# First version of the whole embedding, attention and ternary-FFN layer, hand-scheduled with explicit semaphores over five engines

A Trainium2 kernel in raw Bass, reviewed for correctness before it was run.

## The reference

~~~python
import numpy as np
import jax
import jax.numpy as jnp
def _softmax(x, axis=-1):
    return jax.nn.softmax(x, axis=axis)
def _gelu(x):
    return jax.nn.gelu(x, approximate=True)
def _silu(x):
    return jax.nn.silu(x)
def _sigmoid(x):
    return jax.nn.sigmoid(x)
def _layernorm(x, axis=-1, eps=1e-05):
    m = jnp.mean(x, axis=axis, keepdims=True)
    v = jnp.var(x, axis=axis, keepdims=True)
    return (x - m) / jnp.sqrt(v + eps)
def _scatter_add(tgt, idx, src, axis=0):
    return tgt.at[idx].add(src)
def _segment_sum(src, seg, n):
    return jax.ops.segment_sum(src, seg, n)
kernel_name = 'mk_lm_tower_d1_tok_ids1024_r4_bceca1'
def setup_inputs(seed: int=0):
    np.random.seed(seed)
    _w = jnp.asarray
    def _rec_inputs():
        import jax
        import jax.numpy as jnp
        _rk = jax.random.key(seed)
        x = jax.random.randint(jax.random.fold_in(_rk, 1), (16, 256), 0, 12564, jnp.int32)
        return x
    x = _rec_inputs()
    def _L0_tok_setup():
        import jax, jax.numpy as jnp
        import numpy as np
        VOCAB = 50257
        HIDDEN = 256
        key = jax.random.key(seed)
        k1, k2, k3 = jax.random.split(key, 3)
        seq = jax.random.randint(k1, (8, 1024), 0, VOCAB, dtype=jnp.int64 if jax.config.jax_enable_x64 else jnp.int32)
        bound = 1.0 / np.sqrt(VOCAB)
        W = jax.random.uniform(k2, (HIDDEN, VOCAB), jnp.float32, -bound, bound)
        b = jax.random.uniform(k3, (HIDDEN,), jnp.float32, -bound, bound)
        return {'seq': seq, 'W': W, 'b': b}
    _L0_tok_all = _L0_tok_setup()
    _L0_tok_in = {k: v for k, v in _L0_tok_all.items() if k in ('W', 'b')}
    del _L0_tok_all
    def _L0_attn_setup():
        import jax, jax.numpy as jnp
        import numpy as np
        NUM_HEADS = 16
        key = jax.random.key(seed)
        k1, k2, k3 = jax.random.split(key, 3)
        S, B, E = (512, 4, 256)
        std = float(np.sqrt(2.0 / (E + E)))
        query = jax.random.normal(k1, (S, B, E), dtype=jnp.float32)
        in_proj_weight = jax.random.normal(k2, (3 * E, E), dtype=jnp.float32) * std
        in_proj_bias = jnp.zeros((3 * E,), dtype=jnp.float32)
        out_proj_weight = jax.random.normal(k3, (E, E), dtype=jnp.float32) * std
        out_proj_bias = jnp.zeros((E,), dtype=jnp.float32)
        return {'query': query, 'in_proj_weight': in_proj_weight, 'in_proj_bias': in_proj_bias, 'out_proj_weight': out_proj_weight, 'out_proj_bias': out_proj_bias}
    _L0_attn_all = _L0_attn_setup()
    _L0_attn_in = {k: v for k, v in _L0_attn_all.items() if k in ('in_proj_weight', 'in_proj_bias', 'out_proj_weight', 'out_proj_bias')}
    del _L0_attn_all
    def _L0_ffn_setup():
        import jax, jax.numpy as jnp
        import numpy as np
        EMB = 256
        FF = 4 * EMB
        def _ternary(w):
            scale = jnp.maximum(jnp.mean(jnp.abs(w)), 1e-08)
            w_t = jnp.clip(jnp.round(w / scale), -1.0, 1.0)
            return w + jax.lax.stop_gradient(w_t - w)
        key = jax.random.key(seed)
        kx, k1, k2, kb1, kb2 = jax.random.split(key, 5)
        x = jax.random.normal(kx, (4, 512, EMB), dtype=jnp.float32)
        lim1 = 1.0 / np.sqrt(EMB)
        lim2 = 1.0 / np.sqrt(FF)
        W1 = jax.random.uniform(k1, (FF, EMB), jnp.float32, -lim1, lim1)
        b1 = jax.random.uniform(kb1, (FF,), jnp.float32, -lim1, lim1)
        W2 = jax.random.uniform(k2, (EMB, FF), jnp.float32, -lim2, lim2)
        b2 = jax.random.uniform(kb2, (EMB,), jnp.float32, -lim2, lim2)
        return {'x': x, 'W1': W1, 'b1': b1, 'W2': W2, 'b2': b2}
    _L0_ffn_all = _L0_ffn_setup()
    _L0_ffn_in = {k: v for k, v in _L0_ffn_all.items() if k in ('W1', 'b1', 'W2', 'b2')}
    del _L0_ffn_all
    return {'x': x, 'L0_tok_W': _L0_tok_in['W'], 'L0_tok_b': _L0_tok_in['b'], 'L0_attn_in_proj_weight': _L0_attn_in['in_proj_weight'], 'L0_attn_in_proj_bias': _L0_attn_in['in_proj_bias'], 'L0_attn_out_proj_weight': _L0_attn_in['out_proj_weight'], 'L0_attn_out_proj_bias': _L0_attn_in['out_proj_bias'], 'L0_ffn_W1': _L0_ffn_in['W1'], 'L0_ffn_b1': _L0_ffn_in['b1'], 'L0_ffn_W2': _L0_ffn_in['W2'], 'L0_ffn_b2': _L0_ffn_in['b2']}
def reference(x, L0_tok_W, L0_tok_b, L0_attn_in_proj_weight, L0_attn_in_proj_bias, L0_attn_out_proj_weight, L0_attn_out_proj_bias, L0_ffn_W1, L0_ffn_b1, L0_ffn_W2, L0_ffn_b2):
    import jax
    import jax.numpy as jnp
    def _L0_tok_ref(seq, W, b):
        import jax, jax.numpy as jnp
        import numpy as np
        VOCAB = 50257
        HIDDEN = 256
        out = jnp.take(W, seq, axis=1)
        out = jnp.moveaxis(out, 0, -1) + b
        return out
    def _L0_attn_ref(query, in_proj_weight, in_proj_bias, out_proj_weight, out_proj_bias):
        import jax, jax.numpy as jnp
        import numpy as np
        NUM_HEADS = 16
        S, B, E = query.shape
        H = NUM_HEADS
        hd = E // H
        scale = hd ** (-0.5)
        lin = jnp.einsum('sbe,fe->sbf', query, in_proj_weight) + in_proj_bias
        lin = lin.reshape(S, B * H, 3, hd)
        q = lin[:, :, 0, :]
        k = lin[:, :, 1, :]
        v = lin[:, :, 2, :]
        scores = jnp.einsum('sbd,tbd->bst', q, k) * scale
        attn = jax.nn.softmax(scores.astype(jnp.float32), axis=-1).astype(scores.dtype)
        ctx = jnp.einsum('bst,tbd->sbd', attn, v).reshape(S, B, E)
        out = jnp.einsum('sbe,fe->sbf', ctx, out_proj_weight) + out_proj_bias
        return out
    def _L0_ffn_ref(x, W1, b1, W2, b2):
        import jax, jax.numpy as jnp
        import numpy as np
        EMB = 256
        FF = 4 * EMB
        def _ternary(w):
            scale = jnp.maximum(jnp.mean(jnp.abs(w)), 1e-08)
            w_t = jnp.clip(jnp.round(w / scale), -1.0, 1.0)
            return w + jax.lax.stop_gradient(w_t - w)
        h = jnp.einsum('bsd,fd->bsf', x, _ternary(W1)) + b1
        h = jax.nn.gelu(h, approximate=False)
        out = jnp.einsum('bsf,df->bsd', h, _ternary(W2)) + b2
        return out
    h = _L0_tok_ref(x, L0_tok_W, L0_tok_b)
    h = h + _L0_attn_ref(_layernorm(h, axis=-1), L0_attn_in_proj_weight, L0_attn_in_proj_bias, L0_attn_out_proj_weight, L0_attn_out_proj_bias)
    h = h + _L0_ffn_ref(_layernorm(h, axis=-1), L0_ffn_W1, L0_ffn_b1, L0_ffn_W2, L0_ffn_b2)
    return h
_drawn_inputs = setup_inputs
def setup_inputs(seed=0):
    import zlib
    import numpy as np
    out = dict(_drawn_inputs(seed))
    spreads = {'L0_attn_in_proj_bias': (0.0, 0.1), 'L0_attn_out_proj_bias': (0.0, 0.1)}
    factors = {'L0_ffn_b1': 22.512, 'L0_ffn_b2': 64.0}
    for name, (base, spread) in spreads.items():
        noise = np.random.default_rng([zlib.crc32(name.encode()), seed]).standard_normal(out[name].shape)
        drawn = base * np.exp(spread * noise) if base else spread * noise
        out[name] = jnp.asarray(drawn.astype(out[name].dtype))
    for name, factor in factors.items():
        out[name] = (out[name] * factor).astype(out[name].dtype)
    return out
~~~

## The kernel

A first version; none has passed the check yet.

The kernel gathers 4096 token embeddings, then runs layernorm, 16-head attention over 16-token entries, a second layernorm and a ternary-weight FFN, all resident in SBUF. Attention is a software pipeline over 16 chunks of 256 tokens, with rolled middle trips and peeled ends. Masked 32-key groups and head-masked keys let one matmul cover eight heads. Weights are ternarised on GpSimd beside the attention steps. The FFN uses fp16 high and low parts so that 16-bit matmuls keep near-fp32 accuracy.

~~~python
import numpy as np
import concourse.bass as bass
from concourse import mybir
from contextlib import ExitStack
F32 = mybir.dt.float32
F16 = mybir.dt.float16
BF16 = mybir.dt.bfloat16
I32 = mybir.dt.int32
ALU = mybir.AluOpType
ACT = mybir.ActivationFunctionType
X = mybir.AxisListType.X
P = 128
S, B, E = 16, 256, 256
NH, HD = 16, 16
FF = 4 * E
VOCAB = 50257
KT = E // P
T = 2
CT = T * P
TOK = S * B
NC = TOK // CT
G = P // 32
HG = P // HD
HQ = 4
SW = NH * 32
FB = FF // P
BT = 4
NB = TOK // (BT * P)
SCALE = HD ** -0.5
EPS = 1e-5
FAR = -1e30
COL_BQ, COL_BK, COL_BV, COL_B1, COL_HEAD = 0, 2, 4, 6, 14
N_COLS = COL_HEAD + HG
ROW_TOK, ROW_BO, ROW_B2 = 0, 1, 2
def build(nc, idx, table, rows, cols, wq, wk, wv, wo, w1, w2, ident, mask_l, mask_r, out):
    with ExitStack() as ctx:
        def sb(name, shape, dt=F32):
            return ctx.enter_context(nc.sbuf_tensor(name, shape, dt))
        def pb(name, shape):
            return ctx.enter_context(nc.psum_tensor(name, shape, F32))
        def sem(name):
            return ctx.enter_context(nc.semaphore(name))
        idx_sb = sb("idx_sb", [P, NC * T], I32)
        hid = sb("hid", [P, NC * CT * E // P])
        bias_rows = sb("bias_rows", [P, 3, T * E])
        cols_sb = sb("cols_sb", [P, N_COLS])
        wq_sb = sb("wq_sb", [P, KT, E])
        wk_sb = sb("wk_sb", [P, KT, E])
        wv_sb = sb("wv_sb", [P, KT, E])
        wo_sb = sb("wo_sb", [P, KT, E])
        w1_sb = sb("w1_sb", [P, KT * FF])
        w2_sb = sb("w2_sb", [P, FB * E])
        t1 = sb("t1", [P, KT * FF], BF16)
        t2 = sb("t2", [P, FB * E], BF16)
        id_sb = sb("id_sb", [P, P])
        ml_sb = sb("ml_sb", [2, P])
        mr_sb = sb("mr_sb", [2, SW])
        ml_bf = sb("ml_bf", [2, P], BF16)
        mr_bf = sb("mr_bf", [2, SW], BF16)
        ones = sb("ones", [P, P])
        expo = sb("expo", [P, T])
        part_sum = sb("part_sum", [P, 2, 16])
        abs_sum = sb("abs_sum", [P, 2])
        limit = sb("limit", [P, 2])
        neg_limit = sb("neg_limit", [P, 2])
        above = sb("above", [P, 2, P])
        below = sb("below", [P, 2, P])
        stats1 = sb("stats1", [P, T, 6])
        stats2 = sb("stats2", [P, T, 6])
        mom1 = sb("mom1", [P, T, 2])
        mom2 = sb("mom2", [P, T, 2])
        var1 = sb("var1", [P, T])
        var2 = sb("var2", [P, T])
        rstd1 = sb("rstd1", [P, T])
        rstd2 = sb("rstd2", [P, T])
        n1 = sb("n1", [P, T, E])
        n2 = sb("n2", [P, T, E])
        n1_t = sb("n1_t", [P, KT, CT])
        q_t = sb("q_t", [P, KT, CT])
        k_t = sb("k_t", [P, KT, CT])
        k_x = sb("k_x", [P, KT, HG, CT])
        v_x = sb("v_x", [P, T, G, HQ, NH // HQ * HD])
        row_max = sb("row_max", [P, T, NH])
        shifted = sb("shifted", [P, T, SW])
        prob = sb("prob", [P, T, SW])
        row_sum = sb("row_sum", [P, T * NH])
        row_inv = sb("row_inv", [P, T * NH])
        prob_t = sb("prob_t", [P, T, SW])
        ctx_n = sb("ctx_n", [P, T, E])
        ctx_t = sb("ctx_t", [P, KT, CT])
        n2_hi = sb("n2_hi", [P, KT, TOK], F16)
        n2_lo = sb("n2_lo", [P, KT, TOK], F16)
        act = sb("act", [P, 2, BT * P])
        act_hi = sb("act_hi", [P, 2, FB, BT * P], F16)
        act_lo = sb("act_lo", [P, 2, FB, BT * P], F16)
        y = sb("y", [P, 2, BT, E])
        ps = [pb(f"ps{i}", [P, 512]) for i in range(8)]
        ps_scores = ps[0:2]
        ps_nv = ps[2]
        ps_q = ps[3]
        ps_k = ps[4]
        ps_pt = [ps_q, ps_k]
        ps_ctx = ps[5]
        ps_ct = ps[6]
        ps_on = ps[7]
        idx_landed, rows_landed_dma, cols_landed = sem("idx_landed"), sem("rows_dma"), sem("cols_landed")
        wqk_landed, wvo_landed, wff_landed, const_landed = (sem(n) for n in ("wqk", "wvo", "wff", "const"))
        gathered = [sem(f"gathered{c}") for c in range(NC)]
        names = """emb_landed h_biased stats1_done moments1 var1_ready rstd1_ready n1_ready hbo_ready
            nt_done nts_ready q_done qs_ready k_done ks_ready kx_ready v_done vx_ready
            scores_done max_done shift_done exp_done sum_done inv_done pt_done pts_ready ctx_done ctxn_ready
            ct_done cts_ready attn_done h1_ready stats2_done moments2 var2_ready rstd2_ready n2_ready hb2_ready
            n2t_done n2hi_ready n2lo_ready
            zeroed masks_ready abs_part abs_ready abs_total limit_ready neg_limit_ready cmp_done tern_ready
            up_done gelu_done hi_done lo_done down_done y_ready y_stored0 y_stored1"""
        s = {n: sem(n) for n in names.split()}
        (emb_landed, h_biased, stats1_done, moments1, var1_ready, rstd1_ready, n1_ready, hbo_ready,
         nt_done, nts_ready, q_done, qs_ready, k_done, ks_ready, kx_ready, v_done, vx_ready,
         scores_done, max_done, shift_done, exp_done, sum_done, inv_done, pt_done, pts_ready, ctx_done,
         ctxn_ready, ct_done, cts_ready, attn_done, h1_ready, stats2_done, moments2, var2_ready,
         rstd2_ready, n2_ready, hb2_ready, n2t_done, n2hi_ready, n2lo_ready,
         zeroed, masks_ready, abs_part, abs_ready, abs_total, limit_ready, neg_limit_ready, cmp_done,
         tern_ready, up_done, gelu_done, hi_done, lo_done, down_done, y_ready, y_stored0,
         y_stored1) = s.values()
        y_stored = [y_stored0, y_stored1]
        LEAD, LAG = 2, 2
        def live(j):
            return not isinstance(j, int) or 0 <= j < NC
        def upto(j, per=1):
            return per * j + per
        def lone(eng):
            eng.wait_ge(idx_landed, 16)
        def tile(j, t):
            return bass.ds((j * T + t) * E, E)
        def chunk(j):
            return bass.ds(j * (T * E), T * E)
        def steps(eng, step):
            for c in range(-LEAD, LAG):
                step(c)
            with eng.Fori(LAG, NC - LEAD) as c:
                step(c)
            for c in range(NC - LEAD, NC + LAG):
                step(c)
        block = ctx.enter_context(nc.Block())
        @block.sync
        def _(sp):
            sp.dma_start(idx_sb[:], idx).then_inc(idx_landed, 16)
            sp.dma_start(bias_rows[:], rows).then_inc(rows_landed_dma, 16)
            sp.dma_start(wq_sb[:], wq).then_inc(wqk_landed, 16)
            sp.dma_start(wk_sb[:], wk).then_inc(wqk_landed, 16)
            sp.dma_start(wv_sb[:], wv).then_inc(wvo_landed, 16)
            sp.dma_start(wo_sb[:], wo).then_inc(wvo_landed, 16)
            sp.dma_start(w1_sb[:], w1).then_inc(wff_landed, 16)
            sp.dma_start(w2_sb[:], w2).then_inc(wff_landed, 16)
            for c in range(NC):
                sp.wait_ge(gathered[c], 16 * T).then_inc(emb_landed, 1)
            out_v = out.rearrange("(m t p) e -> m p t e", t=BT, p=P)
            def store(i, b, m):
                sp.wait_ge(y_ready, upto(m))
                lone(sp)
                sp.dma_start(out_v[bass.ds(m, 1)].rearrange("o p t e -> p (o t) e"), y[:, b]).then_inc(y_stored[b], 16)
            with sp.Fori(0, NB // 2) as i:
                for b in range(2):
                    store(i, b, 2 * i + b)
            for b in range(2):
                sp.wait_ge(y_stored[b], 16 * (NB // 2))
        @block.gpsimd
        def _(pool):
            pool.wait_ge(idx_landed, 16)
            def gather(c):
                for t in range(T * c, T * c + T):
                    nc.gpsimd.indirect_dma_start(
                        hid[:, t * E:(t + 1) * E], None, table,
                        bass.IndirectOffsetOnAxis(ap=idx_sb[:, t:t + 1], axis=0),
                    ).then_inc(gathered[c], 16)
            def add_row(j, row):
                return nc.gpsimd.tensor_tensor(hid[:, chunk(j)], hid[:, chunk(j)], bias_rows[:, row, :], ALU.add)
            def inverse_deviation(mom, var, rstd, var_ready, rstd_ready, j):
                nc.gpsimd.tensor_scalar(var[:], mom[:, :, 1], EPS, None, ALU.add).then_inc(var_ready, 1)
                pool.wait_ge(var_ready, upto(j))
                lone(pool)
                nc.gpsimd.tensor_tensor(rstd[:], var[:], expo[:], ALU.pow).then_inc(rstd_ready, 1)
            def step(c):
                if live(c + 3):
                    pool.wait_ge(emb_landed, upto(c + 3))
                    lone(pool)
                    add_row(c + 3, ROW_TOK).then_inc(h_biased, 1)
                if live(c + 2):
                    pool.wait_ge(moments1, upto(c + 2))
                    if live(c + 1):
                        pool.wait_ge(n1_ready, upto(c + 1))
                    lone(pool)
                    inverse_deviation(mom1, var1, rstd1, var1_ready, rstd1_ready, c + 2)
                if live(c - 1):
                    pool.wait_ge(moments2, upto(c - 1))
                    if live(c - 2):
                        pool.wait_ge(n2_ready, upto(c - 2))
                    lone(pool)
                    inverse_deviation(mom2, var2, rstd2, var2_ready, rstd2_ready, c - 1)
                if live(c + 2):
                    pool.wait_ge(n1_ready, upto(c + 2))
                    lone(pool)
                    add_row(c + 2, ROW_BO).then_inc(hbo_ready, 1)
                if live(c - 1):
                    pool.wait_ge(n2_ready, upto(c - 1))
                    lone(pool)
                    add_row(c - 1, ROW_B2).then_inc(hb2_ready, 1)
                if live(c):
                    if not isinstance(c, int) or c > 0:
                        pool.wait_ge(tern_ready, upto(c - 1, 2))
                    for w, src in enumerate((w1_sb, w2_sb)):
                        part = src[:, bass.ds(c * P, P)]
                        lone(pool)
                        nc.gpsimd.tensor_scalar(above[:, w, :], part, limit[:, w:w + 1], None, ALU.is_gt)
                        nc.gpsimd.tensor_scalar(below[:, w, :], part, neg_limit[:, w:w + 1], None, ALU.is_lt)\
                            .then_inc(cmp_done, 1)
                    pool.wait_ge(cmp_done, upto(c, 2))
                    lone(pool)
                    for w, dst in enumerate((t1, t2)):
                        nc.gpsimd.tensor_tensor(dst[:, bass.ds(c * P, P)], above[:, w, :], below[:, w, :],
                                                ALU.subtract).then_inc(tern_ready, 1)
            for c in range(3):
                gather(c)
            nc.gpsimd.memset(expo[:], -0.5).then_inc(zeroed, 1)
            pool.wait_ge(zeroed, 1)
            pool.wait_ge(rows_landed_dma, 16)
            pool.wait_ge(emb_landed, 1)
            add_row(0, ROW_TOK).then_inc(h_biased, 1)
            for c in range(-LEAD, 0):
                step(c)
            for c in range(3, 9):
                gather(c)
            pool.wait_ge(neg_limit_ready, 1)
            step(0)
            for c in range(9, NC):
                gather(c)
            step(1)
            with pool.Fori(LAG, NC - 3) as c:
                step(c)
            for c in range(NC - 3, NC + LAG):
                step(c)
        @block.vector
        def _(dve):
            def moments(stats, mom, done):
                for t in range(T):
                    last = nc.vector.bn_aggr(mom[:, t, :], stats[:, t, :])
                last.then_inc(done, 1)
            def normalise(n, mom, rstd, j, ready):
                for t in range(T):
                    last = nc.vector.tensor_scalar(n[:, t, :], hid[:, tile(j, t)], mom[:, t, 0:1],
                                                   rstd[:, t:t + 1], ALU.subtract, ALU.mult)
                last.then_inc(ready, 1)
            def step(c):
                if live(c - 2):
                    dve.wait_ge(n2hi_ready, upto(c - 2))
                    lone(dve)
                    at = bass.ds((c - 2) * CT, CT)
                    nc.vector.tensor_tensor(n2_lo[:, :, at], ps_on[:].rearrange("p (k n) -> p k n", k=KT),
                                            n2_hi[:, :, at], ALU.subtract).then_inc(n2lo_ready, 1)
                if live(c):
                    if live(c - 1):
                        dve.wait_ge(shift_done, upto(c - 1, T))
                    for t in range(T):
                        dve.wait_ge(scores_done, c * T + t + 1)
                        nc.vector.tensor_reduce(row_max[:, t, :], ps_scores[t][:].rearrange("p (h k) -> p h k", k=32),
                                                X, ALU.max).then_inc(max_done, 1)
                    for t in range(T):
                        if live(c - 1):
                            dve.wait_ge(exp_done, (c - 1) * T + t + 1)
                        dve.wait_ge(max_done, c * T + t + 1)
                        nc.vector.tensor_tensor(shifted[:, t, :].rearrange("p (h k) -> p h k", k=32),
                                                ps_scores[t][:].rearrange("p (h k) -> p h k", k=32),
                                                row_max[:, t, :].unsqueeze(2).to_broadcast([P, NH, 32]),
                                                ALU.subtract).then_inc(shift_done, 1)
                if live(c + 2):
                    dve.wait_ge(h_biased, upto(c + 2))
                    if live(c + 1):
                        dve.wait_ge(moments1, upto(c + 1))
                    lone(dve)
                    for t in range(T):
                        last = nc.vector.bn_stats(stats1[:, t, :], hid[:, tile(c + 2, t)])
                    last.then_inc(stats1_done, 1)
                if live(c + 2):
                    dve.wait_ge(stats1_done, upto(c + 2))
                    if live(c + 1):
                        dve.wait_ge(n1_ready, upto(c + 1))
                        dve.wait_ge(rstd1_ready, upto(c + 1))
                    lone(dve)
                    moments(stats1, mom1, moments1)
                if live(c - 1):
                    dve.wait_ge(hbo_ready, upto(c - 1))
                    dve.wait_ge(attn_done, upto(c - 1))
                    lone(dve)
                    nc.vector.tensor_tensor(hid[:, chunk(c - 1)], ps_on[:], hid[:, chunk(c - 1)], ALU.add)\
                        .then_inc(h1_ready, 1)
                if live(c + 1):
                    dve.wait_ge(ks_ready, upto(c + 1))
                    if live(c):
                        dve.wait_ge(scores_done, upto(c, T))
                    lone(dve)
                    for j in range(HG):
                        last = nc.vector.tensor_scalar(k_x[:, :, j, :], k_t[:],
                                                       cols_sb[:, COL_HEAD + j:COL_HEAD + j + 1], None, ALU.mult)
                    last.then_inc(kx_ready, 1)
                if live(c - 1):
                    dve.wait_ge(h1_ready, upto(c - 1))
                    if live(c - 2):
                        dve.wait_ge(moments2, upto(c - 2))
                    lone(dve)
                    for t in range(T):
                        last = nc.vector.bn_stats(stats2[:, t, :], hid[:, tile(c - 1, t)])
                    last.then_inc(stats2_done, 1)
                if live(c):
                    dve.wait_ge(exp_done, upto(c, T))
                    if live(c - 1):
                        dve.wait_ge(inv_done, upto(c - 1))
                    nc.vector.tensor_reduce(row_sum[:], prob[:].rearrange("p t (h k) -> p (t h) k", k=32), X, ALU.add)\
                        .then_inc(sum_done, 1)
                if live(c - 1):
                    dve.wait_ge(stats2_done, upto(c - 1))
                    if live(c - 2):
                        dve.wait_ge(n2_ready, upto(c - 2))
                        dve.wait_ge(rstd2_ready, upto(c - 2))
                    lone(dve)
                    moments(stats2, mom2, moments2)
                if live(c):
                    dve.wait_ge(sum_done, upto(c))
                    if live(c - 1):
                        dve.wait_ge(ctxn_ready, upto(c - 1))
                    nc.vector.reciprocal(row_inv[:], row_sum[:]).then_inc(inv_done, 1)
                if live(c + 2):
                    dve.wait_ge(rstd1_ready, upto(c + 2))
                    if live(c + 1):
                        dve.wait_ge(nt_done, upto(c + 1))
                    lone(dve)
                    normalise(n1, mom1, rstd1, c + 2, n1_ready)
                if live(c - 1):
                    dve.wait_ge(rstd2_ready, upto(c - 1))
                    if live(c - 2):
                        dve.wait_ge(n2t_done, upto(c - 2))
                    lone(dve)
                    normalise(n2, mom2, rstd2, c - 1, n2_ready)
                if live(c):
                    dve.wait_ge(inv_done, upto(c))
                    dve.wait_ge(ctx_done, upto(c))
                    if live(c - 1):
                        dve.wait_ge(ct_done, upto(c - 1))
                    nc.vector.tensor_tensor(ctx_n[:].rearrange("p t (h d) -> p (t h) d", d=HD),
                                            ps_ctx[:].rearrange("p (h d) -> p h d", d=HD),
                                            row_inv[:].unsqueeze(2).to_broadcast([P, T * NH, HD]),
                                            ALU.mult).then_inc(ctxn_ready, 1)
            nc.vector.memset(v_x[:], 0.0)
            nc.vector.memset(ones[:], 1.0).then_inc(zeroed, 1)
            dve.wait_ge(const_landed, 48)
            nc.vector.tensor_copy(ml_bf[:], ml_sb[:])
            nc.vector.tensor_copy(mr_bf[:], mr_sb[:]).then_inc(masks_ready, 1)
            dve.wait_ge(cols_landed, 16)
            dve.wait_ge(idx_landed, 16)
            step(-2)
            step(-1)
            dve.wait_ge(wff_landed, 32)
            for w, src in enumerate((w1_sb, w2_sb)):
                nc.vector.tensor_reduce(part_sum[:, w, :], src[:].rearrange("p (a n) -> p a n", a=16), X, ALU.add,
                                        apply_absolute_value=True).then_inc(abs_part, 1)
            dve.wait_ge(abs_part, 2)
            nc.vector.tensor_reduce(abs_sum[:], part_sum[:], X, ALU.add).then_inc(abs_ready, 1)
            dve.wait_ge(abs_total, 1)
            nc.vector.tensor_scalar(limit[:], ps_ctx[:, 0:2], 1.0 / (FF * E), 1e-8, ALU.mult, ALU.max)\
                .then_inc(limit_ready, 1)
            dve.wait_ge(limit_ready, 1)
            nc.vector.tensor_scalar(neg_limit[:], limit[:], -0.5, None, ALU.mult).then_inc(limit_ready, 1)
            dve.wait_ge(limit_ready, 2)
            nc.vector.tensor_scalar(limit[:], limit[:], 0.5, None, ALU.mult).then_inc(neg_limit_ready, 1)
            step(0)
            step(1)
            with dve.Fori(LAG, NC - LEAD) as c:
                step(c)
            for c in range(NC - LEAD, NC + LAG):
                step(c)
            def parts(b, m, f):
                slot = f % 2
                n = m * FB + f + 1
                dve.wait_ge(gelu_done, n)
                if not isinstance(m, int) or m >= 2:
                    dve.wait_ge(down_done, (m - 1) * BT)
                nc.vector.tensor_copy(act_hi[:, b, f, :], act[:, slot, :]).then_inc(hi_done, 1)
                dve.wait_ge(hi_done, n)
                nc.vector.tensor_tensor(act_lo[:, b, f, :], act[:, slot, :], act_hi[:, b, f, :], ALU.subtract)\
                    .then_inc(lo_done, 1)
            def finish(b, m, t):
                dve.wait_ge(down_done, m * BT + t + 1)
                if (not isinstance(m, int) or m >= 2) and t == 0:
                    dve.wait_ge(y_stored[b], 8 * (m - b))
                lone(dve)
                last = nc.vector.tensor_tensor(y[:, b, t, :], ps[4 + t][:, 0:E],
                                               hid[:, bass.ds((m * BT + t) * E, E)], ALU.add)
                if t == BT - 1:
                    last.then_inc(y_ready, 1)
            dve.wait_ge(hb2_ready, NC)
            def block_step(b, m):
                for f in range(FB):
                    parts(b, m, f)
                    if f % 2 == 1 and (not isinstance(m, int) or m >= 1):
                        finish(1 - b, m - 1, f // 2)
            for b in range(2):
                block_step(b, b)
            with dve.Fori(1, NB // 2) as i:
                for b in range(2):
                    block_step(b, 2 * i + b)
            for t in range(BT):
                finish(1, NB - 1, t)
        @block.scalar
        def _(act_e):
            act_e.dma_start(id_sb[:], ident).then_inc(const_landed, 16)
            act_e.dma_start(ml_sb[:], mask_l).then_inc(const_landed, 16)
            act_e.dma_start(mr_sb[:], mask_r).then_inc(const_landed, 16)
            act_e.dma_start(cols_sb[:], cols).then_inc(cols_landed, 16)
            act_e.wait_ge(idx_landed, 16)
            act_e.wait_ge(cols_landed, 16)
            def with_bias(dst, src, col, ready):
                for g in range(KT):
                    last = nc.scalar.activation(dst[:, g, :], src[:, g * CT:(g + 1) * CT], ACT.Identity,
                                                bias=cols_sb[:, col + g:col + g + 1])
                last.then_inc(ready, 1)
            def exps(c, t):
                act_e.wait_ge(shift_done, c * T + t + 1)
                if live(c - 1):
                    act_e.wait_ge(sum_done, upto(c - 1))
                    act_e.wait_ge(pt_done, (c - 1) * T + t + 1)
                nc.scalar.activation(prob[:, t, :], shifted[:, t, :], ACT.Exp, scale=SCALE).then_inc(exp_done, 1)
            def step(c):
                if live(c - 2):
                    act_e.wait_ge(n2t_done, upto(c - 2))
                    lone(act_e)
                    nc.scalar.activation(n2_hi[:, :, bass.ds((c - 2) * CT, CT)],
                                         ps_on[:].rearrange("p (k n) -> p k n", k=KT), ACT.Copy)\
                        .then_inc(n2hi_ready, 1)
                if live(c):
                    exps(c, 0)
                if live(c + 1):
                    act_e.wait_ge(nt_done, upto(c + 1))
                    if live(c):
                        act_e.wait_ge(v_done, upto(c))
                    nc.scalar.activation(n1_t[:].rearrange("p k n -> p (k n)"), ps_nv[:], ACT.Copy)\
                        .then_inc(nts_ready, 1)
                if live(c):
                    exps(c, 1)
                if live(c + 1):
                    act_e.wait_ge(q_done, upto(c + 1))
                    with_bias(q_t, ps_q, COL_BQ, qs_ready)
                    act_e.wait_ge(k_done, upto(c + 1))
                    if live(c):
                        act_e.wait_ge(kx_ready, upto(c))
                    with_bias(k_t, ps_k, COL_BK, ks_ready)
                if live(c):
                    for t in range(T):
                        act_e.wait_ge(pt_done, c * T + t + 1)
                        if live(c - 1):
                            act_e.wait_ge(ctx_done, upto(c - 1))
                        nc.scalar.activation(prob_t[:, t, :], ps_pt[t][:], ACT.Copy).then_inc(pts_ready, 1)
                    act_e.wait_ge(ct_done, upto(c))
                    if live(c - 1):
                        act_e.wait_ge(attn_done, upto(c - 1))
                    with_bias(ctx_t, ps_ct, COL_BV, cts_ready)
                if live(c + 1):
                    act_e.wait_ge(v_done, upto(c + 1))
                    if live(c):
                        act_e.wait_ge(ctx_done, upto(c))
                    lone(act_e)
                    for g in range(G):
                        for a in range(HQ):
                            src = ps_nv[32 * g:32 * g + 32, :].rearrange("p (t a n) -> p t a n", t=T, a=HQ)
                            last = nc.scalar.activation(v_x[32 * a:32 * a + 32, :, g, a, :], src[:, :, a, :], ACT.Copy)
                    last.then_inc(vx_ready, 1)
            act_e.wait_ge(zeroed, 2)
            steps(act_e, step)
            def block_step(b, m):
                for f in range(FB):
                    slot = f % 2
                    n = m * FB + f + 1
                    act_e.wait_ge(up_done, n)
                    if (not isinstance(m, int) or m >= 1) or f >= 2:
                        act_e.wait_ge(lo_done, n - 2)
                    nc.scalar.activation(act[:, slot, :], ps[f % 4][:], ACT.Gelu,
                                         bias=cols_sb[:, COL_B1 + f:COL_B1 + f + 1]).then_inc(gelu_done, 1)
            for b in range(2):
                block_step(b, b)
            with act_e.Fori(1, NB // 2) as i:
                for b in range(2):
                    block_step(b, 2 * i + b)
        @block.tensor
        def _(pe):
            def mm(o, l, r, start, stop, **kw):
                return nc.tensor.matmul(o, l, r, start=start, stop=stop, **kw)
            def scores(c, t):
                pe.wait_ge(kx_ready, upto(c))
                pe.wait_ge(qs_ready, upto(c))
                if live(c - 1):
                    pe.wait_ge(shift_done, (c - 1) * T + t + 1)
                mm(ps_scores[t][:], ml_bf[:], mr_bf[:], True, False)
                for k in range(KT):
                    for g in range(G):
                        at = slice(t * P + 32 * g, t * P + 32 * g + 32)
                        last = mm(ps_scores[t][32 * g:32 * g + 32, k * 256:(k + 1) * 256]
                                  .rearrange("p (h n) -> p h n", h=HG),
                                  q_t[:, k, at], k_x[:, k, :, at], False, k == KT - 1)
                last.then_inc(scores_done, 1)
            def attn_out(j):
                pe.wait_ge(cts_ready, upto(j))
                if live(j - 1):
                    pe.wait_ge(n2lo_ready, upto(j - 1))
                for t in range(T):
                    for k in range(KT):
                        last = mm(ps_on[:, t * E:(t + 1) * E], ctx_t[:, k, t * P:(t + 1) * P], wo_sb[:, k, :],
                                  k == 0, k == KT - 1)
                last.then_inc(attn_done, 1)
            def transposes(dst, src):
                for k in range(KT):
                    for t in range(T):
                        last = nc.tensor.transpose(dst[:, k * CT + t * P:k * CT + (t + 1) * P],
                                                   src[:, t, k * P:(k + 1) * P], id_sb[:])
                return last
            def project(dst, w):
                for g in range(KT):
                    for k in range(KT):
                        last = mm(dst[:, g * CT:(g + 1) * CT], w[:, k, g * P:(g + 1) * P], n1_t[:, k, :],
                                  k == 0, k == KT - 1)
                return last
            def step(c):
                if live(c):
                    for t in range(T):
                        scores(c, t)
                if live(c - 1):
                    attn_out(c - 1)
                if live(c + 1):
                    pe.wait_ge(n1_ready, upto(c + 1))
                    if live(c):
                        pe.wait_ge(vx_ready, upto(c))
                    transposes(ps_nv, n1).then_inc(nt_done, 1)
                    pe.wait_ge(nts_ready, upto(c + 1))
                    if live(c - 1):
                        pe.wait_ge(pts_ready, upto(c - 1, T))
                    project(ps_q, wq_sb).then_inc(q_done, 1)
                    project(ps_k, wk_sb).then_inc(k_done, 1)
                if live(c):
                    for t in range(T):
                        pe.wait_ge(exp_done, c * T + t + 1)
                        if live(c + 1):
                            pe.wait_ge([qs_ready, ks_ready][t], upto(c + 1))
                        for a in range(SW // P):
                            last = nc.tensor.transpose(ps_pt[t][:, a * P:(a + 1) * P],
                                                       prob[:, t, a * P:(a + 1) * P], id_sb[:])
                        last.then_inc(pt_done, 1)
                    if live(c - 1):
                        pe.wait_ge(ctxn_ready, upto(c - 1))
                    pe.wait_ge(vx_ready, upto(c))
                    for t in range(T):
                        pe.wait_ge(pts_ready, c * T + t + 1)
                        for a in range(SW // P):
                            for g in range(G):
                                last = mm(ps_ctx[32 * g:32 * g + 32, t * E + a * 64:t * E + (a + 1) * 64]
                                          .rearrange("p (h d) -> p h d", h=HQ),
                                          prob_t[:, t, a * P + 32 * g:a * P + 32 * g + 32],
                                          v_x[:, t, g, :, a * HD:(a + 1) * HD], True, True)
                    last.then_inc(ctx_done, 1)
                if live(c + 1):
                    pe.wait_ge(nts_ready, upto(c + 1))
                    for t in range(T):
                        for k in range(KT):
                            last = mm(ps_nv[:, t * E:(t + 1) * E], n1_t[:, k, t * P:(t + 1) * P], wv_sb[:, k, :],
                                      k == 0, k == KT - 1)
                    last.then_inc(v_done, 1)
                if live(c):
                    pe.wait_ge(ctxn_ready, upto(c))
                    if live(c - 1):
                        pe.wait_ge(cts_ready, upto(c - 1))
                    transposes(ps_ct, ctx_n).then_inc(ct_done, 1)
                if live(c - 1):
                    pe.wait_ge(n2_ready, upto(c - 1))
                    transposes(ps_on, n2).then_inc(n2t_done, 1)
            pe.wait_ge(const_landed, 48)
            pe.wait_ge(masks_ready, 1)
            pe.wait_ge(zeroed, 2)
            step(-2)
            pe.wait_ge(wqk_landed, 32)
            pe.wait_ge(wvo_landed, 32)
            step(-1)
            pe.wait_ge(abs_ready, 1)
            mm(ps_ctx[:, 0:2], ones[:], abs_sum[:], True, True).then_inc(abs_total, 1)
            pe.wait_ge(limit_ready, 1)
            step(0)
            step(1)
            with pe.Fori(LAG, NC - LEAD) as c:
                step(c)
            for c in range(NC - LEAD, NC + LAG):
                step(c)
            pe.wait_ge(tern_ready, upto(NC - 1, 2))
            pe.wait_ge(n2lo_ready, upto(NC - 1))
            pe.wait_ge(shift_done, upto(NC - 1, T))
            def up(m, f):
                n = m * FB + f + 1
                if (not isinstance(m, int) or m >= 1) or f >= 4:
                    pe.wait_ge(gelu_done, n - 4)
                at = bass.ds(m * BT * P, BT * P)
                for i, part in enumerate((n2_hi, n2_lo)):
                    for k in range(KT):
                        last = mm(ps[f % 4][:], t1[:, k * FF + f * P:k * FF + (f + 1) * P], part[:, k, at],
                                  i + k == 0, i + k == 2)
                last.then_inc(up_done, 1)
            def down(b, m, f, t, half):
                if half == 0:
                    if t == 0:
                        pe.wait_ge(lo_done, m * FB + FB)
                    if not isinstance(m, int) or m >= 1:
                        pe.wait_ge(y_ready, upto(m - 1))
                for f in range(half * FB // 2, (half + 1) * FB // 2):
                    for i, part in enumerate((act_hi, act_lo)):
                        last = mm(ps[4 + t][:, 0:E], part[:, b, f, t * P:(t + 1) * P], t2[:, f * E:(f + 1) * E],
                                  f + i == 0, f == FB - 1 and i == 1)
                if half == 1:
                    last.then_inc(down_done, 1)
            def block_step(b, m):
                for f in range(FB):
                    up(m, f)
                    if not isinstance(m, int) or m >= 1:
                        down(1 - b, m - 1, f, f // 2, f % 2)
            for b in range(2):
                block_step(b, b)
            with pe.Fori(1, NB // 2) as i:
                for b in range(2):
                    block_step(b, 2 * i + b)
            for f in range(FB):
                down(1, NB - 1, f, f // 2, f % 2)
def kernel(x, L0_tok_W, L0_tok_b, L0_attn_in_proj_weight, L0_attn_in_proj_bias, L0_attn_out_proj_weight,
           L0_attn_out_proj_bias, L0_ffn_W1, L0_ffn_b1, L0_ffn_W2, L0_ffn_b2):
    import concourse.bacc as bacc
    from concourse.bass_utils import run_bass_kernel_spmd
    arr = np.asarray
    cont = np.ascontiguousarray
    def contract(w):
        w = arr(w)
        return cont(w.reshape(w.shape[0] // P, P, w.shape[1]).transpose(1, 0, 2))
    def by_partition(v):
        return cont(arr(v).reshape(-1, P).T)
    idx = cont(arr(x).T.reshape(NC * T, P).T)
    w_in = arr(L0_attn_in_proj_weight).reshape(NH, 3, HD, E)
    b_in = arr(L0_attn_in_proj_bias).reshape(NH, 3, HD)
    w_v = w_in[:, 2].reshape(NH // HQ, HQ, HD, E).transpose(1, 0, 2, 3).reshape(E, E)
    head = (np.arange(P)[:, None] // HD == np.arange(HG)[None, :]).astype(np.float32)
    cols = cont(np.concatenate([by_partition(b_in[:, 0]), by_partition(b_in[:, 1]), by_partition(b_in[:, 2]),
                                by_partition(L0_ffn_b1), head], axis=1))
    rows = cont(np.broadcast_to(np.stack([np.concatenate([arr(b), arr(b)]) for b in
                                          (L0_tok_b, L0_attn_out_proj_bias, L0_ffn_b2)]), (P, 3, T * E)))
    entry = np.arange(P) // S % 2
    mask_l = cont((entry[None, :] == np.arange(2)[:, None]).astype(np.float32))
    mask_r = cont(np.where(np.arange(SW)[None, :] // S % 2 == np.arange(2)[:, None], 0.0, FAR).astype(np.float32))
    arrays = {
        "idx": idx,
        "table": cont(arr(L0_tok_W).T),
        "rows": rows,
        "cols": cols,
        "wq": contract(w_in[:, 0].reshape(E, E).T),
        "wk": contract(w_in[:, 1].reshape(E, E).T),
        "wv": contract(w_v.T),
        "wo": contract(arr(L0_attn_out_proj_weight).T),
        "w1": contract(arr(L0_ffn_W1).T).reshape(P, KT * FF),
        "w2": contract(arr(L0_ffn_W2).T).reshape(P, FB * E),
        "ident": np.eye(P, dtype=np.float32),
        "mask_l": mask_l,
        "mask_r": mask_r,
    }
    nc = bacc.Bacc("TRN2", target_bir_lowering=False, num_devices=1)
    aps = [nc.dram_tensor(f"in_{n}", a.shape, mybir.dt.from_np(a.dtype), kind="ExternalInput").ap()
           for n, a in arrays.items()]
    out = nc.dram_tensor("out", (TOK, E), F32, kind="ExternalOutput").ap()
    build(nc, *aps, out)
    r = run_bass_kernel_spmd(nc, [{f"in_{n}": a for n, a in arrays.items()}], core_ids=[0])
    return cont(r.results[0]["out"].reshape(B, S, E).transpose(1, 0, 2))
~~~

## The check

The check is the build for the chip, then a run in the instruction-level simulator with its race detector on. The run must end, and the outputs must be finite and agree with the reference within bounds. The ways it can end:

A. it passes
B. a data race: two accesses to the same memory (SBUF, PSUM or DRAM) that nothing orders, a PSUM bank conflict among them
C. a semaphore race: a wait that different increments can meet, or an increment or clear that is not ordered with a wait and can change what the wait sees
D. deadlock or hang: instructions wait on each other for ever, whether the build finds the cycle, the simulator stops, or the run times out
E. NaN or inf turns up in an output or on the way
F. wrong values: finite, but they differ from the reference by more than the check allows
G. a read of memory that was never written or still holds another tile's data, or an access out of bounds
H. the build refuses the kernel: no space, an operand or instruction that the hardware rules do not allow, or a check of the builder such as low-precision accumulation
I. the chip stops the program with an error

## The review, before the run

**Semaphores by producer.** Nearly every semaphore has one producing engine, or is waited at its full total:
- `const_landed` 48, and `wqk_landed`, `wvo_landed` and `wff_landed` 32.
- `gathered[c]` reaches 32 from two DMAs and is waited at `16 * T`.
- `y_stored[b]` is waited at `8 * (m - b)`, which is 16 per earlier store. The next store of a slot is issued only after `finish` has passed that wait, so one DMA per slot is in flight.

The exception is `zeroed`. GpSimd does `nc.gpsimd.memset(expo[:], -0.5).then_inc(zeroed, 1)` and DVE does `nc.vector.memset(ones[:], 1.0).then_inc(zeroed, 1)`. Nothing orders the two.

ACT and PE wait for 2, which needs both. GpSimd does `pool.wait_ge(zeroed, 1)`, which either increment can satisfy. DVE starts its memsets with no wait: 2048 + 128 elements at 0.96 GHz, about 2.3 µs. GpSimd first waits for `idx_landed` and issues six indirect DMAs. DVE's increment will probably arrive first, so this wait says nothing about `expo`.

The data is probably still safe. The first `pow` comes after the chain `add_row(0, ROW_TOK)` → `h_biased` → `moments1`, and `add_row` follows the memset on the same engine. That removes a data race on `expo`, but the wait itself stays ambiguous. This is the least trusted place.

**Deadlock.** Steps -2 to 2 and the tail 14 to 17 were traced.
- DVE step c needs `h_biased` ≥ c+3, and GpSimd step c-1 supplies it.
- PE `attn_out(c-1)` needs `n2lo_ready` for c-2, which DVE produces first in step c from ACT's first action.
- The `limit` detour goes DVE → PE `abs_total` → DVE → GpSimd and closes before step 0.
- In the FFN, `down` of block m-1 needs `lo_done` 8m, which precedes any DVE wait on that `down`.

No cycle was found.

**PSUM.** All eight banks are used.
- `ps_scores[t]` is rewritten after `shift_done`.
- `ps_nv` alternates through `nts_ready` and `vx_ready`.
- `ps_q` and `ps_k` are reused for probability transposes after `qs_ready` and `ks_ready`. At c=15, where those waits vanish, PE had already waited on `pts_ready` for chunk 14.
- `ps_on` is protected by `n2lo_ready`; DVE reads it for `n2_lo` only after `n2hi_ready`, and for `hid` after `attn_done`, ahead of the `n2t_done` that ACT waits for, so ACT and DVE never collide there.
- FFN banks 0–3 and 4–7 are released by the final `n2lo_ready` and `shift_done` waits and by step 15's own waits. Later they are released by `gelu_done` n-4 and `y_ready`.

**Accumulation flags.** The mask matmul starts the whole score bank once, and later score matmuls use `start=False`. The halves of `ps_on`, `ps_q`, `ps_k` and `ps_nv` finish one group before the next starts, so clearing bits over the bank does no harm.

**SBUF reuse.** Every reused buffer has a wait on its last reader: `n1` on `nt_done`, `n1_t` on `v_done`, `k_x` on `scores_done`, `prob` on `sum_done` and `pt_done`, `act` on `lo_done` n-2, `act_hi` on `down_done` (m-1)·4. Same-engine read-after-write has its own semaphore, such as `max_done`, `hi_done` and `var_ready`.

**Space.** The tensors add up to about 208,500 bytes per partition, against about 208 KiB usable by the Trainium skill's SBUF page. They fit narrowly.

**Layout and numerics.**
- Head order (a, hl) matches between `w_v`, the `v_x` blocks and the `ps_ctx` columns. The off-diagonal of `v_x` is zeroed.
- The V bias after averaging is valid because probabilities sum to one.
- Masked scores near -1e30 exponentiate to 0 and stay finite.
- Thresholds at half the mean reproduce round and clip.
- The hi/lo fp16 split keeps error small.

**Build doubts.** GpSimd `ALU.pow`, bf16 weights with fp16 moving data, and matmul output starting at partition 32g with no tile position given look legal but are not proved by the code.

Chances: A 0.24, B 0.06, C 0.50, D 0.04, E 0.01, F 0.04, G 0.02, H 0.08, I 0.01.

Forecast: C

## The result

The version failed with a semaphore race.

~~~text
SemaphoreRace: Pool (I-129) waits for semaphore $163 zeroed >= 1, which can be met by DVE (I-466) (incremented it to 1) and also by Pool (I-126) (incremented it to 2): on hardware the wait may pass after either.
~~~

## The repair

A later version passed the same check. Against the failing version:

~~~diff
--- before.py
+++ after.py
@@ -123,13 +123,14 @@
          tern_ready, up_done, gelu_done, hi_done, lo_done, down_done, y_ready, y_stored0,
          y_stored1) = s.values()
         y_stored = [y_stored0, y_stored1]
+        closed_off, expo_ready = sem("closed_off"), sem("expo_ready")
         LEAD, LAG = 2, 2
         def live(j):
             return not isinstance(j, int) or 0 <= j < NC
         def upto(j, per=1):
             return per * j + per
         def lone(eng):
-            eng.wait_ge(idx_landed, 16)
+            eng.wait_ge(idx_landed, 16).then_inc(closed_off, 1)
         def tile(j, t):
             return bass.ds((j * T + t) * E, E)
         def chunk(j):
@@ -206,23 +207,16 @@
                     lone(pool)
                     add_row(c - 1, ROW_B2).then_inc(hb2_ready, 1)
                 if live(c):
-                    if not isinstance(c, int) or c > 0:
-                        pool.wait_ge(tern_ready, upto(c - 1, 2))
-                    for w, src in enumerate((w1_sb, w2_sb)):
-                        part = src[:, bass.ds(c * P, P)]
-                        lone(pool)
-                        nc.gpsimd.tensor_scalar(above[:, w, :], part, limit[:, w:w + 1], None, ALU.is_gt)
-                        nc.gpsimd.tensor_scalar(below[:, w, :], part, neg_limit[:, w:w + 1], None, ALU.is_lt)\
-                            .then_inc(cmp_done, 1)
-                    pool.wait_ge(cmp_done, upto(c, 2))
+                    pool.wait_ge(cmp_done, upto(c))
                     lone(pool)
                     for w, dst in enumerate((t1, t2)):
-                        nc.gpsimd.tensor_tensor(dst[:, bass.ds(c * P, P)], above[:, w, :], below[:, w, :],
-                                                ALU.subtract).then_inc(tern_ready, 1)
+                        last = nc.gpsimd.tensor_tensor(dst[:, bass.ds(c * P, P)], above[:, w, :], below[:, w, :],
+                                                       ALU.subtract)
+                    last.then_inc(tern_ready, 1)
             for c in range(3):
                 gather(c)
-            nc.gpsimd.memset(expo[:], -0.5).then_inc(zeroed, 1)
-            pool.wait_ge(zeroed, 1)
+            nc.gpsimd.memset(expo[:], -0.5).then_inc(expo_ready, 1)
+            pool.wait_ge(expo_ready, 1)
             pool.wait_ge(rows_landed_dma, 16)
             pool.wait_ge(emb_landed, 1)
             add_row(0, ROW_TOK).then_inc(h_biased, 1)
@@ -230,7 +224,6 @@
                 step(c)
             for c in range(3, 9):
                 gather(c)
-            pool.wait_ge(neg_limit_ready, 1)
             step(0)
             for c in range(9, NC):
                 gather(c)
@@ -253,7 +246,6 @@
             def step(c):
                 if live(c - 2):
                     dve.wait_ge(n2hi_ready, upto(c - 2))
-                    lone(dve)
                     at = bass.ds((c - 2) * CT, CT)
                     nc.vector.tensor_tensor(n2_lo[:, :, at], ps_on[:].rearrange("p (k n) -> p k n", k=KT),
                                             n2_hi[:, :, at], ALU.subtract).then_inc(n2lo_ready, 1)
@@ -290,14 +282,12 @@
                 if live(c - 1):
                     dve.wait_ge(hbo_ready, upto(c - 1))
                     dve.wait_ge(attn_done, upto(c - 1))
-                    lone(dve)
                     nc.vector.tensor_tensor(hid[:, chunk(c - 1)], ps_on[:], hid[:, chunk(c - 1)], ALU.add)\
                         .then_inc(h1_ready, 1)
                 if live(c + 1):
                     dve.wait_ge(ks_ready, upto(c + 1))
                     if live(c):
                         dve.wait_ge(scores_done, upto(c, T))
-                    lone(dve)
                     for j in range(HG):
                         last = nc.vector.tensor_scalar(k_x[:, :, j, :], k_t[:],
                                                        cols_sb[:, COL_HEAD + j:COL_HEAD + j + 1], None, ALU.mult)
@@ -328,17 +318,23 @@
                     if live(c - 1):
                         dve.wait_ge(ctxn_ready, upto(c - 1))
                     nc.vector.reciprocal(row_inv[:], row_sum[:]).then_inc(inv_done, 1)
+                if live(c):
+                    if not isinstance(c, int) or c >= 1:
+                        dve.wait_ge(tern_ready, upto(c - 1))
+                    for w, src in enumerate((w1_sb, w2_sb)):
+                        part = src[:, bass.ds(c * P, P)]
+                        nc.vector.tensor_scalar(above[:, w, :], part, limit[:, w:w + 1], None, ALU.is_gt)
+                        last = nc.vector.tensor_scalar(below[:, w, :], part, neg_limit[:, w:w + 1], None, ALU.is_lt)
+                    last.then_inc(cmp_done, 1)
                 if live(c + 2):
                     dve.wait_ge(rstd1_ready, upto(c + 2))
                     if live(c + 1):
                         dve.wait_ge(nt_done, upto(c + 1))
-                    lone(dve)
                     normalise(n1, mom1, rstd1, c + 2, n1_ready)
                 if live(c - 1):
                     dve.wait_ge(rstd2_ready, upto(c - 1))
                     if live(c - 2):
                         dve.wait_ge(n2t_done, upto(c - 2))
-                    lone(dve)
                     normalise(n2, mom2, rstd2, c - 1, n2_ready)
                 if live(c):
                     dve.wait_ge(inv_done, upto(c))
@@ -371,6 +367,7 @@
             nc.vector.tensor_scalar(neg_limit[:], limit[:], -0.5, None, ALU.mult).then_inc(limit_ready, 1)
             dve.wait_ge(limit_ready, 2)
             nc.vector.tensor_scalar(limit[:], limit[:], 0.5, None, ALU.mult).then_inc(neg_limit_ready, 1)
+            dve.wait_ge(neg_limit_ready, 1)
             step(0)
             step(1)
             with dve.Fori(LAG, NC - LEAD) as c:
@@ -391,7 +388,6 @@
                 dve.wait_ge(down_done, m * BT + t + 1)
                 if (not isinstance(m, int) or m >= 2) and t == 0:
                     dve.wait_ge(y_stored[b], 8 * (m - b))
-                lone(dve)
                 last = nc.vector.tensor_tensor(y[:, b, t, :], ps[4 + t][:, 0:E],
                                                hid[:, bass.ds((m * BT + t) * E, E)], ALU.add)
                 if t == BT - 1:
@@ -466,13 +462,12 @@
                     act_e.wait_ge(v_done, upto(c + 1))
                     if live(c):
                         act_e.wait_ge(ctx_done, upto(c))
-                    lone(act_e)
                     for g in range(G):
                         for a in range(HQ):
                             src = ps_nv[32 * g:32 * g + 32, :].rearrange("p (t a n) -> p t a n", t=T, a=HQ)
                             last = nc.scalar.activation(v_x[32 * a:32 * a + 32, :, g, a, :], src[:, :, a, :], ACT.Copy)
                     last.then_inc(vx_ready, 1)
-            act_e.wait_ge(zeroed, 2)
+            act_e.wait_ge(zeroed, 1)
             steps(act_e, step)
             def block_step(b, m):
                 for f in range(FB):
@@ -580,7 +575,7 @@
                     transposes(ps_on, n2).then_inc(n2t_done, 1)
             pe.wait_ge(const_landed, 48)
             pe.wait_ge(masks_ready, 1)
-            pe.wait_ge(zeroed, 2)
+            pe.wait_ge(zeroed, 1)
             step(-2)
             pe.wait_ge(wqk_landed, 32)
             pe.wait_ge(wvo_landed, 32)
@@ -594,7 +589,7 @@
                 step(c)
             for c in range(NC - LEAD, NC + LAG):
                 step(c)
-            pe.wait_ge(tern_ready, upto(NC - 1, 2))
+            pe.wait_ge(tern_ready, NC)
             pe.wait_ge(n2lo_ready, upto(NC - 1))
             pe.wait_ge(shift_done, upto(NC - 1, T))
             def up(m, f):
~~~

## Which parts matter

Each of these was run through the same check:

- the repair without its part at lines 335 to 341 (from `lone(dve)`) of the failing version: passed the check
- the repair without its part at lines 374 to 469 (from `step(0)`) of the failing version: passed the check
- the repair without its part at lines 293 to 331 (from `lone(dve)`) of the failing version: deadlocked ("DeadlockException: Deadlock detected! / simulate(): machine quiescent with 5 timeline(s) still parked — deadlock: /   core 0 I-1225: parked on SemWait { wait: SyncWait { sync_type: semaphore, id: 150, ant_name: Some("ct_done"), wait_mode: sem_ge_imm, wait_value: Some(2), wait_reg: None }, receive_overhead_ns: 4 }")
- the repair without its part at lines 475 to 597 (from `act_e.wait_ge(zeroed, 2)`) of the failing version: deadlocked ("DeadlockException: Deadlock detected! / simulate(): machine quiescent with 13 timeline(s) still parked — deadlock: /   core 0 I-1158: parked on SemWait { wait: SyncWait { sync_type: semaphore, id: 163, ant_name: Some("zeroed"), wait_mode: sem_ge_imm, wait_value: Some(2), wait_reg: None }, receive_overhead_ns: 4 }")
- only the part of the repair at lines 126 to 132 (from `LEAD, LAG = 2, 2`) of the failing version: failed with a semaphore race, as before
- only the part of the repair at lines 293 to 331 (from `lone(dve)`) of the failing version: failed with a semaphore race, as before

## Why

The fault is one semaphore with two unordered producers and a wait below their sum.

On GpSimd the code reads `nc.gpsimd.memset(expo[:], -0.5).then_inc(zeroed, 1)` and then `pool.wait_ge(zeroed, 1)`. On DVE, independently, stands `nc.vector.memset(ones[:], 1.0).then_inc(zeroed, 1)`. The semaphore ends at 2. ACT and PE wait for 2 and so need both increments, but the GpSimd wait needs only one of them.

DVE issues its memsets with no wait before them. GpSimd first waits for `idx_landed` and issues six gathers. In the simulator DVE therefore counted first. The tool reports DVE (I-466) "incremented it to 1" and Pool (I-126) "incremented it to 2". The wait, I-129, could pass on DVE's count before the `expo` memset had finished, although the wait stands there to order that memset.

**What cures it.** The repair gives the memset its own semaphore. It declares `expo_ready`, writes `.then_inc(expo_ready, 1)` on the memset and waits with `pool.wait_ge(expo_ready, 1)`. `zeroed` is then incremented by DVE alone, and the ACT and PE waits drop to 1. Each of these two counts now has one producer and each wait on them says what it is placed for, so this cures the ambiguity rather than hiding it.

**What the runs of parts show.**
- Only the declarations and the `lone` change (lines 126 to 132): the same race, since the Pool lines still used `zeroed`.
- Without lines 475 to 597: deadlock on `zeroed` >= 2. In code order the two waiters are ACT and PE, each before its first step. The only remaining increment is the one on the DVE memset, so the count stops at 1. The tool does not say which engine owns I-1158.
- Without lines 293 to 331: deadlock, first shown on `ct_done` >= 2. That part holds the new DVE compares, the only producer of `cmp_done` in the repair. GpSimd stops at the end of `step(0)` on `cmp_done` >= 1. It never reaches `step(1)`, which makes the fourth `rstd1_ready`. DVE in its `step(1)` waits for `rstd1_ready` >= 4, ahead of its second `ctxn_ready`. PE waits for that before its second `ct_done`, and ACT waits for `ct_done` >= 2. This chain is read from the code. The part matters because the repair moved the compares, not because of the race.
- Only lines 293 to 331: the same race.
- Without lines 335 to 341, or without lines 374 to 469: passed. The `lone` removals there and `dve.wait_ge(neg_limit_ready, 1)` have nothing to do with the fault.

Moving the compares to DVE, the changed counts of `cmp_done` and `tern_ready`, and the `.then_inc(closed_off, 1)` in `lone` touch neither increment of `zeroed`. No wait on `closed_off` appears in the repair.

**A small repair of the reported race (read from the code, not run).** Keep the failing version. Add `expo_ready`, put it on the `expo` memset and its wait, and change the two waits on `zeroed` from 2 to 1.

**Not settled.** The Pool part of the repair, which mixes the `expo_ready` lines with the compare rework, was not run alone or left out. The tool reported only this race, so the evidence does not show whether the failing version had a second fault that the other changes remove.

## On a chip

Probably only the checker objects here: the first `pow` on `expo` waits for `moments1`, which depends on `h_biased` from `add_row(0, ROW_TOK)`, issued on GpSimd after the memset. By the Trainium skill's "GPSIMD Engine Reference", each core finishes its own share of one instruction before starting the next, so the completed `add_row` implies a finished memset. This rests on the code and that page; no chip run is shown.

## The review in hindsight

The forecast was right, and the review named the exact pair of increments and the exact wait. The deciding step was listing semaphores by producer and isolating `zeroed` as the exception, then comparing its total of 2 with `pool.wait_ge(zeroed, 1)`. It also predicted the order that the tool reports: DVE first, because GpSimd waits for `idx_landed` and issues six indirect DMAs beforehand.

It kept two questions apart. It found the data on `expo` probably safe through `h_biased` and `moments1`, yet still held the wait ambiguous and chose the semaphore race over the data race.

Its build doubts about `ALU.pow` on GpSimd, bf16 weights with fp16 moving data and outputs starting at partition 32g are answered by the repaired version, which keeps all three and passed. No real flaw stands out.

## What to carry to other kernels

For every semaphore, list the engines that increment it. Where two unordered producers share one, a wait for less than their sum can be met by the wrong one, and the race detector refused it here although other waits appear to protect the data. Give each setup event its own semaphore, and when an increment moves away, recount every wait on the old one and add a wait on the new one wherever the moved event is still needed: the run that left the waits on `zeroed` at 2 deadlocked.
